# A change to a kernel

A Trainium2 kernel in raw Bass. Each change is traced through the code before it is run; then its result is given, and at the end why.

## The inputs

From the reference program:

~~~python
kernel_name = 'mk_gnn_resnorm_d1_gnn_r32_455fe7'
~~~

The reference program's inputs, by name, type and shape:

~~~text
x: float32 [3125, 128]
src: int32 [53125]
dst: int32 [53125]
L0_gnn_W1: float32 [128, 256]
L0_gnn_as1: float32 [4, 64]
L0_gnn_ad1: float32 [4, 64]
L0_gnn_b1: float32 [256]
L0_gnn_s1W: float32 [128, 256]
L0_gnn_s1b: float32 [256]
L0_gnn_W2: float32 [256, 256]
L0_gnn_as2: float32 [4, 64]
L0_gnn_ad2: float32 [4, 64]
L0_gnn_b2: float32 [256]
L0_gnn_s2W: float32 [256, 256]
L0_gnn_s2b: float32 [256]
L0_gnn_W3: float32 [256, 768]
L0_gnn_as3: float32 [6, 128]
L0_gnn_ad3: float32 [6, 128]
L0_gnn_b3: float32 [128]
L0_gnn_s3W: float32 [256, 128]
L0_gnn_s3b: float32 [128]
~~~

## The kernel

This version passes the check below. Parts that the changes do not touch are left out, as marked.

~~~python
from contextlib import ExitStack
import math
import numpy as np
import concourse.bass as bass
from concourse import mybir
F32 = mybir.dt.float32
I32 = mybir.dt.int32
ALU = mybir.AluOpType
ACT = mybir.ActivationFunctionType
AX = mybir.AxisListType
P = 128
N = 3125
NB = -(-N // P)
NP = NB * P
E = 53125
# ... lines 16 to 18 left out
W = 32
GT = P // W
BN = W - 1
CUTS = 544
CG = 68
# ... lines 24 to 30 left out
BLKS = -(-N // NODES)
XP = N // BLKS
TB = 20
ETILES = BLKS * TB
PAIRS_B = TB // 2
TILES_END = 10
STEP = 17
RING = 3 * STEP
FRONT = P + P // 2
GRID = -(-(E + P // 2) // P)
PW = 21
EXT = 48
RUN = 2 * EXT + P
MW = 2 * (RUN + 1)
CB = 5
CR = CB * TB
NCH = BLKS // CB
# ... lines 48 to 50 left out
LEAD = 2 * P
TRAIL = 12 * P
PADALL = LEAD + E + TRAIL
# ... lines 54 to 57 left out
LEADW = ZW - 4 * PW
# ... lines 59 to 104 left out
def before(of, B):
    return sum(of(b % BLKS) for b in range(B))
def general_path(nc, mem, ps, sem, entered, x, src, dst, params, out):
# ... lines 108 to 127 left out
    edges = sb("edges", [P, 3 * CUTS])
    idx = edges[:, 0:CUTS].bitcast(I32)
# ... lines 130 to 133 left out
    ident = sb("ident", [P, P])
    iota = sb("iota", [P, W])
    spare = sb("spare", [1, 50], I32)
    ones = sb("ones", [1, P])
# ... lines 138 to 194 left out
    def onehots_of(l, par):
        at = 2 * GT * l.H * W + par * l.CT * W
# ... lines 197 to 200 left out
    def ab(l, par):
        if l.number == 2 and par == 1:
            return edges[:, 0:1536]
        at = 1792 + par * l.Q * P
# ... lines 205 to 269 left out
    def give(eng, *names):
        for name in names:
            eng.sem_inc(sem(name), CREDIT[name])
    def give_dma(eng, at, *names):
        for k, name in enumerate(names):
            eng.dma_start(spare[0:1, at + 8 * k:at + 8 * k + 8],
                          src[0:8].unsqueeze(0)).then_inc(sem(name), CREDIT[name])
    def hold(eng, name):
        eng.sem_inc(sem("held"), 1)
# ... lines 279 to 291 left out
    def pipeline(eng, *stages):
        lags = [lag for lag, _ in stages]
        first, end = -(-max(lags) // 2), (NB + min(lags)) // 2
# ... lines 295 to 312 left out
    ACT_LAG, DVE_LAG = 1, 2
    def due(engine, CT, t):
        return [k for k, at in enumerate(STEP_SLOTS[CT][engine]) if at == t]
    def bases(eng, l, c, lag=0):
# ... lines 317 to 323 left out
    def table0_stored(eng):
        eng.wait_ge(sem("features_out"), 32)
        eng.wait_ge(sem("scores_stored"), 32)
        for par in range(2):
            eng.wait_ge(sem(f"xT_out{par}"), after(f"xT_out{par}", 16 * PAIRS[par]))
    def agg_done(eng, l):
        eng.wait_ge(sem("window"), after("window", 4 * (l.tile0 + l.tiles)))
        eng.wait_ge(sem("merged"), after("merged", l.tile0 + l.tiles))
# ... lines 332 to 354 left out
    def cut_pe(pe):
        pe.wait_ge(sem("cut_first"), 1)
        nc.tensor.matmul(ps[0][:, 0:TILES], lhsT=ones[0:1, :], rhs=firstF, start=True, stop=True).then_inc(sem("cut_spread"), 1)
# ... lines 358 to 360 left out
        for k, (name, rows) in enumerate((("cut_edges", cutD), ("cut_edges", cutS), ("cut_factor", cutF))):
            pe.wait_ge(sem(name), 1)
            for g in range(NG8):
                at = ps[2 + k][:, g * CG:(g + 1) * CG] if g < NG8 - 1 else ps[5 + k][:, 0:CG]
                nc.tensor.transpose(at, rows[:, g, :], ident[0:CG, 0:CG]).then_inc(sem("cut_turned"), 1)
        pe.wait_ge(sem("cut_dst"), 2)
        nc.tensor.matmul(ps[0][:, 0:half], lhsT=ones[0:1, :], rhs=cutE[0:1, 0:half], start=True, stop=True).then_inc(sem("cut_firsts"), 1)
        nc.tensor.matmul(ps[1][:, 0:CG], lhsT=ones[0:1, :], rhs=cutE[0:1, half:CUTS], start=True, stop=True).then_inc(sem("cut_firsts"), 1)
# ... lines 369 to 433 left out
    def general_sync(sp):
# ... lines 435 to 438 left out
        for rows, arr in ((srcR, src), (dstR, dst)):
            whole = 3 * TG * P
            left = E - whole
            sp.dma_start(rows[:, 0:3, :], arr[0:whole].rearrange("(g p e) -> p g e", g=3, p=TG)).then_inc(sem("edges_in"), 16)
            sp.dma_start(rows[0:left // P, 3, :], arr[whole:whole + left // P * P].rearrange("(p e) -> p e", e=P)).then_inc(sem("edges_in"), 16)
            sp.dma_start(rows[left // P:left // P + 1, 3, 0:left % P],
                         arr[whole + left // P * P:E].rearrange("(p e) -> p e", p=1)).then_inc(sem("edges_in"), 16)
        sp.wait_ge(sem("nexts_clear"), 1)
        sp.dma_start(nextI[:, 0:3].unsqueeze(2), dst[P:P + 3 * TG * P].rearrange("(g p e) -> p g e", g=3, p=TG)[:, :, 0:1], allow_slow_non_contiguous=True).then_inc(sem("nexts_in"), 16)
        sp.dma_start(nextI[0:TG - 2, 3:4], dst[P * (3 * TG + 1):P * (TILES - 1)].rearrange("(p e) -> p e", e=P)[:, 0:1], allow_slow_non_contiguous=True).then_inc(sem("nexts_in"), 16)
        sp.dma_start(nextI[TG - 2:TG - 1, 3:4], dst[P * (TILES - 1):P * (TILES - 1) + 1].unsqueeze(0), allow_slow_non_contiguous=True).then_inc(sem("nexts_in"), 16)
# ... lines 450 to 459 left out
        for k, rows in enumerate((srcF, dstF, factR)):
            sp.dma_start(rows_d[:, k * P:(k + 1) * P].rearrange("(g p) e -> p g e", p=TG), rows).then_inc(sem("edges_out"), 16)
# ... lines 462 to 465 left out
        def load_tile_scores(l, c, pair, par):
            first = bases(sp, l, c)
# ... lines 468 to 473 left out
            for t in range(l.CT):
                j = t % GT
                sp.dma_start(bblk[j * W:(j + 1) * W, par, t * l.H:(t + 1) * l.H],
                             dtable[l.number][bass.ds(first[t], W), :]).then_inc(sem(f"bwin{par}"), 16)
            for h in range(l.H):
                sp.dma_start(mask[h * l.CT:(h + 1) * l.CT, par, :],
                             masks_d[bass.ds(c * l.CT, l.CT), :]).then_inc(sem(f"mask{par}"), 16)
            sp.dma_start(joins[0:1, par, 0:l.CT], joins_d[0:1, bass.ds(c * l.CT, l.CT)]).then_inc(sem(f"mask{par}"), 16)
            sp.dma_start(arow[0:1, par, 0:l.H * (l.CT + 1)].rearrange("p (h t) -> p h t", h=l.H)[:, :, 1:l.CT + 1],
                         wide(joins_d[1:2, bass.ds(c * l.CT, l.CT)], 1, [1, l.H, l.CT])).then_inc(sem(f"mask{par}"), 16)
        def load_block(l, k, pair, par):
            sp.wait_ge(sem("skip_done"), after("skip_done", NB * l.number + k + 1 - 2))
            hold(sp, "sp")
            sp.dma_start(xT[:, par, 0:l.D].rearrange("p (d n) -> p d n", n=P),
                         xT_d[l.number].rearrange("(d p) n -> p d n", p=P)[:, :, bass.ds(k * P, P)]).then_inc(sem(f"block_in{par}"), 16)
        def load_residual(k, pair, par):
            sp.wait_ge(sem("features"), after("features", NB * 2 + k + 1 - 2))
            hold(sp, "sp")
            sp.dma_start(x0[:, par, :], table[0][bass.ds(k * P, P), 0:P]).then_inc(sem(f"residual_in{par}"), 16)
        def store_rows(s, k, pair, par):
# ... lines 494 to 496 left out
            sp.dma_start(table[s][bass.ds(k * P, P), :], xo[:, par, 0:l.ROW]).then_inc(sem(f"row_out{par}"), 16)
            sp.dma_start(dtable[s][bass.ds(k * P, P), :], bo[:, par, 0:l.H]).then_inc(sem(f"row_out{par}"), 16)
            sp.dma_start(xT_d[s].rearrange("(d p) n -> p d n", p=P)[:, :, bass.ds(k * P, P)],
                         xoT[:, par, 0:l.D].rearrange("p (d n) -> p d n", n=P)).then_inc(sem(f"row_out{par}"), 16)
        def store_transposed(k, pair, par):
            sp.wait_ge(sem("row_copied"), after("row_copied", k + 1))
            hold(sp, "sp")
            sp.dma_start(xT_d[0][:, bass.ds(k * P, P)], xoT[:, par, 0:P]).then_inc(sem(f"xT_out{par}"), 16)
        def load_input(k, pair, par):
            last = isinstance(k, int) and k == NB - 1
            rows = N - (NB - 1) * P if last else P
# ... lines 508 to 511 left out
            sp.dma_start(xo[0:rows, par, 0:P], x[bass.ds(k * P, rows), :]).then_inc(sem(f"input{par}"), 16)
# ... lines 513 to 520 left out
        def layers(plan):
            for l in plan:
# ... lines 523 to 529 left out
                sp.wait_ge(sem("bases_made"), 1)
# ... lines 531 to 558 left out
    def general_gpsimd(pool):
        entered(pool)
        give_dma(pool, 16, "rows0", "rows1")
        pool.memset(ident[:, :], 0.0).then_inc(sem("ident_zero"), 1)
        pool.wait_ge(sem("ident_zero"), 1)
        pool.affine_select(out=ident[:, :], in_=ident[:, :], compare_op=ALU.not_equal, fill=1.0, base=0,
                           pattern=[[-1, P]], channel_multiplier=1).then_inc(sem("ident"), 1)
# ... lines 566 to 575 left out
        def layers(plan):
            for l in plan:
                s = l.number
                rows = g_rows(l)
# ... lines 580 to 584 left out
                def gather(c, pair, par, more):
                    n = l.chunk0 + c
                    T = l.tile0 + c * l.CT
                    pool.wait_ge(sem(f"rows{par}"), after(f"rows{par}", l.slot0 + 16 * l.CT * pair))
                    hold(pool, "pool")
                    pool.tensor_copy(islot[:, par, 0:l.CT], idx[:, bass.ds(c * l.CT, l.CT)]).then_inc(sem("islot"), 1)
                    pool.wait_ge(sem("islot"), n + 1)
                    for t in range(l.CT):
# ... lines 593 to 597 left out
                        ).then_inc(sem(f"rows{par}"), 16)
# ... lines 599 to 601 left out
    def general_scalar(act):
# ... lines 603 to 621 left out
        def layers(plan):
            for l in plan:
                s = l.number
                HT = l.HT
                act.wait_ge(sem("bases_made"), 1)
# ... lines 627 to 661 left out
                def chunk(c, pair, par, more):
                    first = bases(act, l, c, ACT_LAG)
                    for t in range(l.CT):
                        if not (first_chunk(c) and t < ACT_LAG):
                            before = t < ACT_LAG
# ... lines 667 to 677 left out
                def copy_block(k, pair, par):
                    act.wait_ge(sem("heads_done"), after("heads_done", NB * s + k + 1 - 2))
                    hold(act, "act")
                    nc.scalar.activation(ab(l, par)[:, 0:l.Q * P].rearrange("p (q n) -> p q n", n=P),
                                         sums(l)[:, :, bass.ds(k * P, P)], ACT.Copy).then_inc(sem("sums_copied"), 1)
# ... lines 683 to 695 left out
    def general_tensor(pe):
        entered(pe)
        give(pe, "turned", "turned_used", "summed", "heads_done", "skip_done", "row_scored", "row_turned")
        pe.wait_ge(sem("ident"), 1)
        for k, (name, rows) in enumerate((("dst_float", dstF), ("src_float", srcF), ("factors_made", factR))):
            pe.wait_ge(sem(name), 1)
            for g in range(NG4):
                nc.tensor.transpose(ps[k][:, g * TG:(g + 1) * TG], rows[:, g, :], ident[0:TG, 0:TG]).then_inc(sem("edges_turned"), 1)
        pe.wait_ge(sem("ones"), 1)
        pe.wait_ge(sem("dstE"), 1)
        nc.tensor.matmul(ps[3][:, 0:TILES], lhsT=ones[0:1, :], rhs=dstE[0:1, :], start=True, stop=True).then_inc(sem("firsts"), 1)
        nc.tensor.matmul(ps[6][0:1, 0:TILES], lhsT=ident[:, P - 1:P], rhs=dstE, start=True, stop=True).then_inc(sem("firsts"), 1)
# ... lines 708 to 732 left out
        def layers(plan):
            for l in plan:
                s, H, CT, HT = l.number, l.H, l.CT, l.HT
                rows = g_rows(l)
                def turn(c, par, g):
                    pe.wait_ge(sem("turned_copied"), after("turned_copied", pairs_before(l, c, g)))
                    pe.wait_ge(sem("onehots"), pairs_before(l, c, g) + 1)
                    for k in range(2):
                        nc.tensor.transpose(ps[4][:, k * P:k * P + P], onehots_of(l, par)[:, (g + k) * P:(g + k + 1) * P],
                                            ident[:, :]).then_inc(sem("turned"), 1)
# ... lines 743 to 752 left out
                def score_step(step, c, pair, par):
# ... lines 754 to 760 left out
                    elif step == half + 1:
                        pe.wait_ge(sem("scored"), n + 1)
                        hold(pe, "pe")
                        nc.tensor.transpose(ps[6][0:HT, 0:P], scl[:, 0:HT], ident[:, :]).then_inc(sem("score_turned"), 1)
                    elif step == half + 2:
                        pe.wait_ge(sem("segmax"), n + 1)
                        hold(pe, "pe")
                        nc.tensor.transpose(ps[7][0:1, 0:HT], mseg[0:HT, 0:1], ident[0:HT, 0:HT]).then_inc(sem("ends"), 1)
                        nc.tensor.transpose(ps[7][0:1, 128:128 + HT], mseg[0:HT, P - 1:P], ident[0:HT, 0:HT]).then_inc(sem("ends"), 1)
                    elif step == half + 3:
                        pe.wait_ge(sem("running"), n + 1)
                        nc.tensor.matmul(ps[7][0:HT, 256:257], lhsT=rrow[:, 0:HT], rhs=ones[0:1, 0:1], start=True, stop=True).then_inc(sem("spread"), 1)
                        pe.wait_ge(sem("factor"), n + 1)
                        nc.tensor.matmul(ps[7][:, 384:384 + HT], lhsT=ones[0:1, :], rhs=frow[:, 0:HT], start=True, stop=True).then_inc(sem("spread"), 1)
                    else:
                        pe.wait_ge(sem("wT"), n + 1)
                        hold(pe, "pe")
                        nc.tensor.transpose(ps[6][:, 128:128 + HT], wT[0:HT, :], ident[0:HT, 0:HT]).then_inc(sem("weights_turned"), 1)
# ... lines 779 to 806 left out
                for k in range(NB):
                    last = nc.tensor.transpose(ps[7][:, k * H:(k + 1) * H], dm[0:H, k * P:(k + 1) * P], ident[0:H, 0:H])
# ... lines 809 to 811 left out
                def head_products(k, pair, par):
# ... lines 813 to 815 left out
                    for bank, h0, h1 in halves:
                        for h in range(h0, h1):
                            at = (h - h0) * l.C
                            for d in range(l.ND):
                                last = nc.tensor.matmul(ps[bank + par][:, at:at + l.C],
# ... lines 821 to 837 left out
    def general_vector(v):
# ... lines 839 to 859 left out
        v.memset(ones[:, :], 1.0).then_inc(sem("ones"), 1)
# ... lines 861 to 885 left out
        v.tensor_copy(idx[:, 0:TILES], ps[1][:, 0:TILES]).then_inc(sem("idx_made"), 1)
# ... lines 887 to 889 left out
        v.tensor_copy(baseI[:, DVE_LAG:DVE_LAG + TILES], dstE[0:1, :]).then_inc(sem("bases_made"), 1)
        v.wait_ge(sem("firsts"), 2)
# ... lines 892 to 912 left out
        def layers(plan):
            for l in plan:
                s, H, CT, HT, C1 = l.number, l.H, l.CT, l.HT, l.CT + 1
                rows = g_rows(l)
# ... lines 917 to 925 left out
                v.wait_ge(sem("bases_made"), 1)
                def onehots(c, par, g):
                    v.tensor_tensor(onehots_of(l, par)[:, g * P:(g + 2) * P].rearrange("p (t w) -> p t w", w=W),
                                    wide(iota[:, :], 1, [P, 2 * GT, W]),
                                    wide(dloc[:, bass.ds(c * CT + g * GT, 2 * GT)], 2, [P, 2 * GT, W]),
                                    ALU.is_equal).then_inc(sem("onehots"), 1)
                def score_step(step, c, pair, par):
# ... lines 933 to 937 left out
                    elif step == half:
                        v.wait_ge(sem("turned_used"), after("turned_used", l.group0 + (c + 1) * l.GROUPS))
                        v.wait_ge(sem(f"rows{par}"), after(f"rows{par}", l.slot0 + 16 * CT * (pair + 1)))
                        v.tensor_tensor(by_head(sc[:, 0:HT]), rows[:, par * CT:(par + 1) * CT, l.D:l.ROW].rearrange("p t h -> p h t"),
# ... lines 942 to 967 left out
                    elif step == half + 3:
# ... lines 969 to 975 left out
                        v.tensor_tensor(by_head(fdg[0:H, 0:HT]), by_head(fac[0:H, par, 0:HT]),
                                        wide(ident[0:H, 0:H], 2, [H, H, CT]), ALU.mult).then_inc(sem("own_factor"), 1)
# ... lines 978 to 980 left out
                    else:
                        v.wait_ge(sem("weights_turned"), n + 1)
                        v.tensor_tensor(wE[:, par, 0:HT].rearrange("p (t h) -> p t h", h=H),
                                        ps[6][:, 128:128 + HT].rearrange("p (h t) -> p t h", h=H),
                                        wide(factE[:, bass.ds(c * CT, CT)], 2, [P, CT, H]), ALU.mult).then_inc(sem("weights"), 1)
                def weight(c, pair, par, g):
# ... lines 987 to 991 left out
                    for t in range(GT):
                        w = wE[:, par, (g * GT + t) * H:(g * GT + t + 1) * H]
                        last = v.tensor_tensor(weighted_of(l, g)[:, t * H * W:(t + 1) * H * W].rearrange("p (h w) -> p h w", w=W),
# ... lines 995 to 1000 left out
                def merge(T, t, par, at):
# ... lines 1002 to 1004 left out
                    v.tensor_tensor(tmp[:, t % 2, 0:l.Q].rearrange("p (d h) -> p d h", h=H),
                                    sums(l)[:, :, bass.ds(at, 1)].rearrange("p (d h) o -> p d (h o)", h=H),
# ... lines 1007 to 1009 left out
                    v.tensor_tensor(sums(l)[:, :, bass.ds(at, 1)].rearrange("p q o -> p (q o)"), tmp[:, t % 2, 0:l.Q],
                                    z[:, 0:l.QW].rearrange("p (q w) -> p q w", w=W)[:, :, 0], ALU.add).then_inc(sem("merged"), 1)
                def chunk(c, pair, par, more):
                    first = bases(v, l, c, DVE_LAG)
                    for t in range(CT):
# ... lines 1015 to 1021 left out
                        if not (first_chunk(c) and t < DVE_LAG):
                            merge(l.tile0 + c * CT + t - DVE_LAG, (t - DVE_LAG) % CT, par if t >= DVE_LAG else 1 - par, first[t])
# ... lines 1024 to 1056 left out
                def combine(k, pair, par):
# ... lines 1058 to 1063 left out
                    if s < 2:
                        dep(v.tensor_tensor(t1[:, 0:l.HC].rearrange("p (h c) -> p h c", c=l.C),
                                            ps[par][:, 0:l.HC].rearrange("p (h c) -> p h c", c=l.C),
                                            wide(rden[:, bass.ds(k * H, H)], 2, [P, H, l.C]), ALU.mult))
                        v.wait_ge(sem("skip_done"), after("skip_done", eb + 1))
                        v.tensor_tensor(t, t1[:, 0:l.HC], ps[2 + par][:, 0:l.OUT], ALU.add).then_inc(sem("scaled"), 1)
                    else:
                        for half in range(2):
                            last = v.tensor_tensor(t1[:, half * 384:(half + 1) * 384].rearrange("p (h c) -> p h c", c=l.C),
                                                   ps[2 * half + par][:, 0:384].rearrange("p (h c) -> p h c", c=l.C),
                                                   wide(rden[:, bass.ds(k * H + 3 * half, 3)], 2, [P, 3, l.C]), ALU.mult)
# ... lines 1075 to 1081 left out
                def activate(k, pair, par):
# ... lines 1083 to 1090 left out
                    else:
                        y = sums(l)[:, 0, bass.ds(k * P, P)]
# ... lines 1093 to 1100 left out
                        v.tensor_copy(moments[:, bass.ds(k, 1), :].rearrange("p a b -> p (a b)"), moment).then_inc(sem("features"), 1)
# ... lines 1102 to 1119 left out
def fast_path(nc, mem, flag, ps, sem, lsem, x, src, dst, params, out):
    at = [0]
    def sb(shape, dt=F32):
        size = int(np.prod(shape[1:]))
        a = mem[0:shape[0], at[0]:at[0] + size]
        at[0] += size
        assert at[0] <= MEM, at[0]
# ... lines 1127 to 1134 left out
    dst_p, src_p = dram("dst_p", (PADALL,), I32), dram("src_p", (PADALL,), I32)
    mask_d = dram("mask_d", (ETILES, MW))
    dloc_d = dram("dloc_d", (ETILES, P))
# ... lines 1138 to 1145 left out
    wohb = [sb([P, LEADW + TB * 6 * PW]) for _ in range(2)]
    windows0 = at[0]
    oh = [sb([P, TB, PW]) for _ in range(2)]
    oht = [sb([GR, GB, P]) for _ in range(2)]
    gt = [sb([NODES, TB, PW]) for _ in range(2)]
    dlb = [sb([GR, GB, P]) for _ in range(2)]
    mask = [sb([6 * TB, MW]) for _ in range(2)]
    assert at[0] - windows0 >= BLKS * P
    idx = sb([P, ETILES], I32)
    again, dloc, baseB = sb([P, ETILES]), sb([P, ETILES]), sb([P, ETILES])
    baseI = sb([1, BLKS * PAIRS_B], I32)
    ident, iotaF, neg21, ones = sb([P, P]), sb([P, P]), sb([P, PW]), sb([P, P])
    m6, ncol = sb([P, GT5]), sb([P, 1])
    bd, sc0, scl = sb([GR, GB * GT5 * 6]), sb([P, 6 * TB]), sb([P, 6 * (TB + 2)])
    fsc, mseg, expo, wT = (sb([6 * TB, RUN]) for _ in range(4))
    guarded, share, alpha = (sb([6 * TB, P]) for _ in range(3))
# ... lines 1162 to 1169 left out
    colI, negI = sb([P, P], I32), sb([P, PW], I32)
    sI, sF = sb([CR, CR], I32), sb([CR, CR])
    mlow, cols, colw = sb([P, GT5]), sb([CR, 6]), sb([P, 1])
    padD, padS, lead = sb([P, TRAIL // P], I32), sb([P, TRAIL // P], I32), sb([P, LEAD // P], I32)
    base, base0, dfirst, lowest, flags = sb([CR, NCH]), sb([CR, NCH]), sb([CR, NCH]), sb([CR, NCH]), sb([P, 2])
    late, first, final, outside = sb([CR, 1]), sb([CR, 1]), sb([CR, 1]), sb([CR, 2, NCH])
    baseF, gap, gaps, total = sb([1, ETILES]), sb([1, BLKS * PAIRS_B]), sb([1, 2]), sb([1, 2])
    stage0 = sb([P, 2, 256])
    early = [TB * DENSE[0].ROW]
# ... lines 1179 to 1184 left out
    X = by_chunk(scratch(XP, BLKS * 132), 132)
    XI = mem[0:XP, windows0:windows0 + BLKS * P].rearrange("p (k c) -> p k c", c=P)
    dR = by_chunk(scratch(CR, NCH * RUN).bitcast(I32), RUN)
    dRF = by_chunk(scratch(CR, NCH * RUN), RUN)
    mR = by_chunk(scratch(CR, NCH * MW), MW)
    ne = by_chunk(scratch(CR, NCH * (RUN - 1)), RUN - 1)
    rowI, rowF = scratch(1, 6 * CR + GR).bitcast(I32), scratch(1, 6 * CR + GR)
    sR = by_chunk(wohb[0][0:CR, LEADW:LEADW + 640].bitcast(I32), P)
    sRF, dlR = by_chunk(wohb[0][0:CR, LEADW + 640:LEADW + 1280], P), by_chunk(wohb[0][0:CR, LEADW + 1280:LEADW + 1920], P)
    eqR, fR, dR48 = (by_chunk(wohb[1][0:CR, LEADW + k * 640:LEADW + (k + 1) * 640], P) for k in range(3))
# ... lines 1195 to 1204 stand in the diff
        return DVE_STEPS.index(name) + 1
    def slot(B, t):
        return (STEP * (B % BLKS % 3) + t) % RING
    def rows_of(l, B, t0, t1):
        at = slot(B, t0) * l.ROW
        return ring[:, at:at + (t1 - t0) * l.ROW].rearrange("p (t c) -> p t c", c=l.ROW)
    def sums_of(l, B):
        return sumb[B % 2][:, 0:l.Q * SUMW].rearrange("p (q n) -> p q n", n=SUMW)
    def woh_of(l, B):
        return wohb[B % 2][:, LEADW:LEADW + TB * l.H * PW].rearrange("p (t h w) -> p t h w", h=l.H, w=PW)
# ... lines 1215 to 1219 left out
    def scores_of(l):
        return scl[:, 0:l.H * (TB + 2)]
# ... lines 1222 to 1228 left out
    PAIRS0 = [before(pairs, B) for B in range(TOTAL + 1)]
    GROUPS0 = [before(groups, B) for B in range(TOTAL + 1)]
# ... lines 1231 to 1233 left out
        return ps[ZB[(PAIRS0[B] + p) % 4]]
    def z_free(eng, B, p):
        q = PAIRS0[B] + p - 4
        if q >= 0:
            B0 = max(b for b in range(TOTAL) if PAIRS0[b] <= q)
            p0 = q - PAIRS0[B0]
            if p0:
                eng.wait_ge(lsem("col_added"), added(B0, p0))
            else:
                eng.wait_ge(lsem("evacuated"), q + 1)
# ... lines 1244 to 1267 stand in the diff
            sp.wait_ge(sem("X_copied"), c + 1)
            sp.wait_ge(sem("dve_made"), dve_count(f"x_scored{c}"))
            sp.dma_start(feats[0].rearrange("(p k) c -> p k c", k=BLKS)[:, c * CB:(c + 1) * CB, :],
                         X[:, c * CB:(c + 1) * CB, :]).then_inc(sem("feats0_out"), 16)
        sp.wait_ge(sem("dve_made"), dve_count("mask_rows"))
        sp.dma_start(mask_d.rearrange("(c r) e -> r c e", r=CR), mR).then_inc(sem("prep_rows_out"), 16)
        for l in DENSE[1:]:
            w = params[l.number]
            sp.dma_start(Wt[l.number], w["W"].rearrange("(d p) c -> p d c", p=P)).then_inc(sem(f"score_weights{l.number}"), 16)
            for k, name in enumerate(("as", "ad")):
# ... lines 1278 to 1284 left out
    def fast_sp(sp):
        def load_mask(B):
# ... lines 1287 to 1291 left out
            sp.dma_start(mask[B % 2][0:GT5 * groups(i) * l.H, :], wide(mask_d[i * TB:i * TB + GT5 * groups(i), :], 1, [GT5 * groups(i), l.H, MW])).then_inc(lsem(f"mask{B % 2}"), 16)
        def load_locals(B):
# ... lines 1294 to 1298 left out
            for g in range(GB):
                sp.dma_start(dlb[B % 2][:, g, :], wide(dloc_d[i * TB + GT5 * g:i * TB + GT5 * (g + 1), :], 1, [GT5, PW, P])).then_inc(lsem(f"locals{B % 2}"), 16)
# ... lines 1301 to 1345 left out
    def gather_block(pool, B):
        l, i = placed(B)
        for tile in new_tiles(i):
            t = tile + 1 - STEP * i
            if tile + 1 >= RING:
                left = tile + 1 - RING
                reader = left // STEP
                pool.wait_ge(lsem("summed"), PAIRS0[B - i + reader] + (left - STEP * reader) // 2 + 1)
            pool.indirect_dma_start(out=rows_of(l, B, t, t + 1)[:, 0, :], out_offset=None, in_=feats[l.number],
                                    in_offset=bass.IndirectOffsetOnAxis(ap=idx[:, i * TB + t:i * TB + t + 1], axis=0)
                                    ).then_inc(sem(f"rows{B % 3}"), 16)
    def prepare_pool(pool):
        def const(ap, pattern, base=0, channel_multiplier=0):
            pool.iota(ap, pattern=pattern, base=base, channel_multiplier=channel_multiplier).then_inc(sem("iotas"), 1)
        pool.iota(padD, pattern=[[1, TRAIL // P]], base=4000, channel_multiplier=TRAIL // P).then_inc(sem("pads_made"), 1)
        pool.iota(lead, pattern=[[1, LEAD // P]], base=-1000, channel_multiplier=LEAD // P).then_inc(sem("pads_made"), 1)
        const(rowI[:, 0:5 * CR], [[CB * NODES, NCH], [NODES, CB], [0, TB]])
        const(rowI[:, 5 * CR:6 * CR], [[0, CB], [1, TB]])
        const(rowI[:, 6 * CR:6 * CR + GR], [[0, GT5], [1, PW]])
        const(idI, [[1, P]], channel_multiplier=-1)
        const(sI, [[-2, CR // 2], [0, 2]], channel_multiplier=1)
# ... lines 1367 to 1369 left out
        const(negI, [[-1, PW]])
        pool.wait_ge(sem("dve_made"), dve_count("indices_made"))
        pool.wait_ge(sem("feats0_out"), 16 * NCH)
# ... lines 1373 to 1375 left out
    def fast_pool(pool):
        pool.wait_ge(sem("prep_rows_out"), 32)
        pool.wait_ge(sem("dve_made"), dve_count("tables_made"))
        for B in range(1, TOTAL):
            l, i = placed(B)
            if l.number and i == 0:
                for par, count in enumerate(stored(B - 1)):
                    pool.wait_ge(lsem(f"row_stored{par}"), count)
            gather_block(pool, B)
    def prepare_act(act):
        w = params[0]
        load_fifth(act, 0)
        act.dma_start(Wt[0], w["W"].rearrange("(d p) c -> p d c", p=P)).then_inc(sem("score_weights0"), 16)
# ... lines 1389 to 1394 stand in the diff
            n = min(4, BLKS - 4 * k)
            act.wait_ge(sem("pe_prep"), pe_count(f"x_turned{k}"))
            nc.scalar.activation(xT[:, 0, :].rearrange("f (p k) -> f k p", k=BLKS)[:, 4 * k:4 * k + n, :],
                                 ps[5 + k % 2][:, 0:n * XP].rearrange("f (k p) -> f k p", p=XP), ACT.Copy).then_inc(sem("xT_made"), 1)
            if 2 <= k:
                c = k - 2
                nc.scalar.activation(X[:, c * CB:(c + 1) * CB, 0:P], XI[:, c * CB:(c + 1) * CB, :], ACT.Copy).then_inc(sem("X_copied"), 1)
        act.wait_ge(sem("pe_prep"), pe_count("bases_spread"))
        nc.scalar.activation(baseB, ps[1][:, 0:ETILES], ACT.Copy).then_inc(sem("baseB_made"), 1)
    def fast_act(act):
# ... lines 1405 to 1409 left out
        def evacuate(B, p, bases):
# ... lines 1411 to 1417 left out
            else:
                act.wait_ge(lsem("evacuated"), PAIRS0[B] + p)
                o, i_ = sums_of(l, B)[:, :, bass.ds(bases[p] + 1, PW - 1)], z[:, :, :, 1:PW]
# ... lines 1421 to 1446 left out
        act.wait_ge(sem("dve_made"), dve_count("tables_made"))
# ... lines 1448 to 1477 left out
    def prepare_pe(pe):
        pe.wait_ge(sem("dve_made"), dve_count("rows_cast"))
        for k in range(6):
            nc.tensor.matmul(ps[4][0:CR, k:k + 1], lhsT=rowF[0:1, k * CR:(k + 1) * CR], rhs=ones[0:1, 0:1], start=True, stop=True)
        nc.tensor.matmul(ps[4][0:GR, 8:9], lhsT=rowF[0:1, 6 * CR:6 * CR + GR], rhs=ones[0:1, 0:1], start=True, stop=True).then_inc(sem("pe_prep"), 1)
        def turn_x(k):
            n = min(4, BLKS - 4 * k)
            if k < 2:
                pe.wait_ge(sem("x_in0"), 32)
            else:
                pe.wait_ge(sem("x_in1"), 48)
            if k >= 2:
                pe.wait_ge(sem("xT_made"), k - 1)
            for j in range(n):
                last = nc.tensor.transpose(ps[5 + k % 2][:, j * XP:(j + 1) * XP], XI[:, 4 * k + j, :], ident[0:XP, 0:XP])
            last.then_inc(sem("pe_prep"), 1)
        columns = xT[:, 0, :].rearrange("f (p k) -> f k p", k=BLKS)
        def score_x(c):
            pe.wait_ge(sem("xT_made"), (2, 3, 4, 5, 7)[c])
# ... lines 1497 to 1522 stand in the diff
            if c == 4:
                pe.wait_ge(sem("dve_made"), dve_count("x_scored1"))
# ... lines 1525 to 1533 stand in the diff
        last.then_inc(sem("pe_prep"), 1)
    def fast_pe(pe):
        def spread_windows(B):
            l, i = placed(B)
            pe.wait_ge(lsem("node_windows"), B + 1)
            if l.number and i == 0:
                pe.wait_ge(lsem("row_scores"), 2 * BLKS * l.number)
            for g in range(groups(i)):
                last = nc.tensor.matmul(ps[3][0:GR, g * l.H:(g + 1) * l.H], lhsT=gt[B % 2].rearrange("p t w -> p (t w)")[0:nodes(i), g * GR:(g + 1) * GR],
                                        rhs=dnode[l.number % 2][0:nodes(i), i, 0:l.H], start=True, stop=True)
# ... lines 1544 to 1552 left out
        def turn_scores(B):
# ... lines 1554 to 1556 left out
            nc.tensor.matmul(ps[3][0:HT, 32:32 + EXT], lhsT=s[:, 0:HT], rhs=ident[:, P - EXT:P], start=True, stop=True)
            nc.tensor.transpose(ps[3][0:HT, 32 + EXT:32 + EXT + P], s[:, H:H + HT], ident)
            nc.tensor.matmul(ps[3][0:HT, 32 + EXT + P:32 + RUN], lhsT=s[:, 2 * H:2 * H + HT], rhs=ident[:, 0:EXT],
                             start=True, stop=True).then_inc(lsem("scores_turned"), 1)
        def turn_weights(B):
# ... lines 1562 to 1564 left out
            nc.tensor.transpose(ps[4][:, 128:128 + HT], alpha[0:HT, :], ident[0:HT, 0:HT]).then_inc(lsem("weights_back"), 1)
# ... lines 1566 to 1596 left out
        def turn_row(B):
            l, i = placed(B)
            if l.number < 2:
# ... lines 1600 to 1603 left out
                for d in range(2):
                    last = nc.tensor.transpose(ps[6][:, d * NODES:d * NODES + n], rowb[B % 2][0:n, d * P:(d + 1) * P], ident[0:n, 0:n])
# ... lines 1606 to 1615 left out
        pe.wait_ge(sem("dve_made"), dve_count("tables_made"))
# ... lines 1617 to 1664 left out
    def build_windows(v, B, part):
        i = B % BLKS
        if part == 0:
            v.scalar_tensor_tensor(out=gt[B % 2], in0=wide(baseB[0:NODES, i * TB:(i + 1) * TB], 2, [NODES, TB, PW]), scalar=ncol[0:NODES, :],
                                   in1=wide(neg21[0:NODES, :], 1, [NODES, TB, PW]), op0=ALU.subtract, op1=ALU.is_equal).then_inc(lsem("node_windows"), 1)
        elif part == 1:
            if B >= 2:
                v.wait_ge(lsem("weighted"), GROUPS0[B - 1])
            v.tensor_tensor(oh[B % 2], wide(iotaF[:, 0:PW], 1, [P, TB, PW]), wide(dloc[:, i * TB:(i + 1) * TB], 2, [P, TB, PW]),
                            ALU.is_equal).then_inc(lsem("onehots"), 1)
        else:
            v.wait_ge(lsem(f"locals{B % 2}"), 16 * GB * (B // 2 + 1))
            v.tensor_scalar(oht[B % 2], dlb[B % 2], colw[0:GR, :], None, ALU.is_equal).then_inc(lsem("windows_built"), 1)
    def prepare_dve(v):
        v.memset(padS, 0).then_inc(sem("pads_made"), 1)
        link(v, v.memset(ones, 1.0))
        v.wait_ge(sem("iotas"), 3)
        v.tensor_copy(rowF, rowI).then_inc(sem("dve_made"), 1)
        v.wait_ge(sem("iotas"), 9)
        v.tensor_scalar(ident, idI, 0.0, None, ALU.is_equal)
# ... lines 1685 to 1691 stand in the diff
        v.tensor_copy(colw[0:GR, :], ps[4][0:GR, 8:9])
        link(v, v.tensor_copy(cols, ps[4][0:CR, 0:6]))
        v.tensor_scalar(late, cols[:, 5:6], 2.0, None, ALU.is_ge)
        v.tensor_scalar(first, cols[:, 5:6], 0.0, None, ALU.is_equal)
        v.tensor_scalar(final, cols[:, 5:6], float(TB - 1), None, ALU.is_equal)
        v.memset(flags, 0.0)
        v.memset(scl, 0.0)
        v.memset(ring[:, 0:262], 0.0)
        v.memset(wohb[0][:, 0:LEADW], 0.0)
        v.memset(wohb[1][:, 0:LEADW], 0.0)
        v.memset(mR[:, :, 0:1], -BIG)
        v.memset(mR[:, :, RUN:RUN + 1], -BIG)
# ... lines 1704 to 1717 stand in the diff
        v.tensor_scalar(base, base0, late[:, 0:1], None, ALU.mult).then_inc(sem("dve_made"), 1)
        v.wait_ge(sem("dve_made"), dve_count("bases_made"))
        link(v, v.tensor_tensor(lowest, base, cols[:, 0:NCH], ALU.add))
        v.tensor_tensor(dlR, own, wide(lowest, 2, [CR, NCH, P]), ALU.subtract).then_inc(sem("dve_made"), 1)
        link(v, v.tensor_tensor(dR48, own, dRF[:, :, 2 * EXT:2 * EXT + P], ALU.is_equal))
        v.tensor_reduce(flags[0:CR, 0:1], dR48, axis=AX.XY, op=ALU.max)
        v.tensor_tensor(outside[:, 0, :], dRF[:, :, EXT - 1:EXT].rearrange("p c o -> p (c o)"), cols[:, 0:NCH], ALU.is_ge)
        link(v, v.scalar_tensor_tensor(out=outside[:, 1, :], in0=cols[:, 0:NCH], scalar=float(NODES), in1=dRF[:, :, EXT + P:EXT + P + 1].rearrange("p c o -> p (c o)"),
                                       op0=ALU.add, op1=ALU.is_gt))
        v.tensor_scalar(outside[:, 0, :], outside[:, 0, :], first[:, 0:1], None, ALU.mult)
        link(v, v.tensor_scalar(outside[:, 1, :], outside[:, 1, :], final[:, 0:1], None, ALU.mult))
        v.tensor_reduce(flags[0:CR, 1:2], outside, axis=AX.XY, op=ALU.max).then_inc(sem("dve_made"), 1)
        v.wait_ge(sem("pe_prep"), pe_count("base_row"))
        pair_bases = ps[4][0:1, 0:ETILES].rearrange("p (b t) -> p b t", t=2)[:, :, 0]
        v.tensor_copy(baseI, pair_bases)
        v.tensor_copy(baseF, ps[4][0:1, 0:ETILES]).then_inc(sem("dve_made"), 1)
        def x_scored(c):
            v.wait_ge(sem("pe_prep"), pe_count(f"x_scores{c}"))
            v.tensor_copy(X[:, c * CB:(c + 1) * CB, P:P + 4], ps[XBANK[c]][0:XP, 0:4 * CB].rearrange("p (k c) -> p k c", c=4)).then_inc(sem("dve_made"), 1)
        v.wait_ge(sem("dve_made"), dve_count("base_row_kept"))
        nine = baseF.rearrange("p (b t) -> p b t", t=TB)
        gap9 = gap.rearrange("p (b t) -> p b t", t=PAIRS_B)
        end = BLKS - 1
        top = pairs(end) - 1
        v.tensor_tensor(gap9[:, :, 0:PAIRS_B - 1], nine[:, :, 2:TB:2], nine[:, :, 0:TB - 2:2], ALU.subtract)
        link(v, v.tensor_scalar(gap9[:, :, PAIRS_B - 1:PAIRS_B], nine[:, :, TB - 2:TB - 1], -1.0, float(NODES - 1), ALU.mult, ALU.add))
        link(v, v.memset(gap9[:, end:BLKS, top + 1:PAIRS_B], 0.0))
        link(v, v.tensor_scalar(gap9[:, end:BLKS, top:top + 1], nine[:, end:BLKS, 2 * top:2 * top + 1], -1.0, float(nodes(end) - 1), ALU.mult, ALU.add))
        link(v, v.tensor_reduce(gaps[:, 0:1], gap, axis=AX.X, op=ALU.max))
        v.tensor_scalar(gaps[:, 1:2], gaps[:, 0:1], float(PW - 1), None, ALU.is_gt)
        x_scored(0)
        v.wait_ge(sem("pe_prep"), pe_count("flags_summed"))
# ... lines 1750 to 1760 stand in the diff
        link(v, v.tensor_copy(dloc, ps[3][:, 0:ETILES]))
        x_scored(3)
        x_scored(4)
        v.wait_ge(sem("baseB_made"), 1)
        v.wait_ge(sem("pe_prep"), pe_count("node_scores"))
        n = nodes(BLKS - 1)
        v.tensor_copy(dnode[0][:, 0:BLKS - 1, 0:4], ps[7][0:NODES, 128:124 + 4 * BLKS].rearrange("p (b c) -> p b c", c=4))
        v.tensor_copy(dnode[0][0:n, BLKS - 1, 0:4], ps[7][0:n, 124 + 4 * BLKS:128 + 4 * BLKS])
        v.wait_ge(sem("pe_prep"), pe_count("factors_turned"))
        v.tensor_scalar(again, ps[2][:, 0:ETILES], LN2, None, ALU.mult).then_inc(sem("dve_made"), 1)
        v.wait_ge(sem("dve_made"), dve_count("tables_made"))
    def fast_dve(v):
# ... lines 1773 to 1779 left out
        def score(B):
# ... lines 1781 to 1784 left out
            v.wait_ge(sem(f"rows{B % 3}"), rows_landed(B))
            turn = min(T, RING - slot(B, 0))
            for t0, t1 in ((0, turn), (turn, T)):
                if t0 < t1:
                    last = v.tensor_tensor(sc0[:, t0 * l.H:t1 * l.H].rearrange("p (t h) -> p t h", h=l.H), rows_of(l, B, t0, t1)[:, :, l.D:l.ROW],
# ... lines 1790 to 1795 left out
            v.tensor_tensor(scores_of(l)[:, l.H:l.H + HT].rearrange("p (t h) -> p t h", h=l.H), sc0[:, 0:HT].rearrange("p (t h) -> p t h", h=l.H),
                            wide(again[:, i * TB:i * TB + T], 2, [P, T, l.H]), ALU.add).then_inc(lsem("scored"), 1)
        def segment_max(B):
            l, i = placed(B)
            HT = GT5 * groups(i) * l.H
            turned = ps[3][0:HT, 32:32 + RUN]
            v.wait_ge(lsem(f"mask{B % 2}"), 16 * (B // 2 + 1))
            v.wait_ge(lsem("scores_turned"), B + 1)
            v.tensor_tensor_scan(fsc[0:HT, :], mask[B % 2][0:HT, 0:RUN], turned, 0.0, ALU.add, ALU.max).then_inc(lsem("forward"), 1)
            v.wait_ge(lsem("forward"), B + 1)
            v.tensor_tensor_scan(mseg[0:HT, ::-1], mask[B % 2][0:HT, RUN:0:-1], fsc[0:HT, ::-1], 0.0,
# ... lines 1807 to 1809 left out
        def alphas(B):
            l, i = placed(B)
            HT = GT5 * groups(i) * l.H
            own = slice(EXT, EXT + P)
            within = mask[B % 2][0:HT, RUN + 1:MW]
            v.wait_ge(lsem("weights_T"), B + 1)
            v.tensor_tensor_scan(fsc[0:HT, :], within[:, 0:RUN], wT[0:HT, :], 0.0, ALU.mult, ALU.add).then_inc(lsem("summed_forward"), 1)
            v.wait_ge(lsem("summed_forward"), B + 1)
            v.tensor_tensor_scan(mseg[0:HT, RUN - 1:EXT - 1:-1], within[:, RUN:EXT:-1], fsc[0:HT, RUN - 1:EXT - 1:-1], 0.0,
# ... lines 1819 to 1835 left out
        def add_column(B, p, bases):
            l, i = placed(B)
            z = sums_psum(l, bank(B, p))
            c = sums_of(l, B)[:, :, bass.ds(bases[p], 1)].rearrange("p (d h) o -> p d (h o)", h=l.H)
# ... lines 1840 to 1951 left out
    return dve_count("path_known"), {"sync": (prepare_sp, settled_sp, fast_sp), "gpsimd": (prepare_pool, settled_pool, fast_pool), "scalar": (prepare_act, None, fast_act),
            "tensor": (prepare_pe, None, fast_pe), "vector": (prepare_dve, None, fast_dve)}
def build(nc, x, src, dst, params, out):
    ctx = ExitStack()
    with ctx:
        sems = {}
        def sem(name):
            if name not in sems:
                sems[name] = ctx.enter_context(nc.semaphore(name))
            return sems[name]
# ... lines 1962 to 1968 left out
        mem = ctx.enter_context(nc.sbuf_tensor("mem", [P, MEM], F32))
        flag = ctx.enter_context(nc.sbuf_tensor("flag", [1, 1], I32))
        ps = [ctx.enter_context(nc.psum_tensor(f"ps{i}", [P, 512], F32)) for i in range(8)]
        known, fast = fast_path(nc, mem, flag[0:1, 0:1], ps, sem, branch(), x, src, dst, params, out)
        def entered(eng):
            eng.sem_inc(sem("general_entered"), 1)
            eng.wait_ge(sem("general_entered"), 5)
        general = general_path(nc, mem, ps, branch(), entered, x, src, dst, params, out)
        block = ctx.enter_context(nc.Block())
        def run(eng, name):
            prepare, settled, layers = fast[name]
            prepare(eng)
            eng.wait_ge(sem("dve_made"), known)
            _, (irregular,) = nc.values_load_multi_w_load_instructions(
                flag[0:1, 0:1], engines=[eng.engine], min_val=0, max_val=1, skip_runtime_bounds_check_because="the flag is 0 or 1")
            with eng.If(irregular > 0):
                if settled is not None:
                    settled(eng)
                general[name](eng)
            with eng.Else():
                layers(eng)
# ... lines 1990 to 2004 left out
def kernel(**inputs):
# ... lines 2006 to 2013 left out
    x, src, dst = put("x"), put("src"), put("dst")
# ... lines 2015 to 2019 left out
    build(nc, x, src, dst, params, out)
    r = run_bass_kernel_spmd(nc, [arrays], core_ids=[0])
    return r.results[0]["out_0"]
~~~

## The check

Each version is built for the chip and then run in the instruction-level simulator with its race detector on. The run must end, and the outputs must be finite and agree with the reference within bounds. A version can fail by a data race, a semaphore race, a deadlock, NaN or inf, wrong values, a read of memory that it has not written, or a refusal by the build. The simulator fills memory that was never written with NaN and refuses most reads of bytes that still belong to an earlier tile. The race detector takes semaphore waits and drains, with what follows from them, as order. Queue order serves between TensorE's matmuls and transposes, except in the row-tile case below; on another engine it does not order a compute instruction's write after an earlier compute instruction's read, whatever the distance. It also counts as data races, when nothing orders them, two engines on one PSUM bank and 32-partition quadrant, reads included; two matmuls from different row tiles of one tiling mode into one bank and quadrant; and two Pool instructions in which different Q7 cores both read or both write the same 16 partitions, the cores being counted from each operand's start partition. A wait on an engine's compute instruction covers its earlier compute instructions. Most reads of SBUF or PSUM bytes last written under another tensor's name are refused, padding included.

## Change 1, to the kernel above

~~~diff
--- before.py
+++ after.py
@@ -1195,10 +1195,10 @@
     stage = [stage0, sumb[1][:, 0:512].rearrange("p (k c) -> p k c", k=2),
              sumb[0][:, 0:1536].rearrange("p (k c) -> p k c", k=2)]
     prod = sumb[1][:, 512:1280]
-    PE_STEPS = ("columns", "src_turned", "pair_firsts", "base_row", "x_turned0", "x_turned1", "locals_turned", "x_turned2", "bases_spread", "x_scores0",
-                "flags_summed", "x_turned3", "x_scores1", "x_turned4", "x_scores2", "x_turned5", "x_scores3", "x_turned6", "x_scores4", "node_scores", "factors_turned")
-    DVE_STEPS = ("rows_cast", "x_vectors", "src_cast", "firsts", "indices_made", "bases_made", "local_rows", "flags_made", "base_row_kept",
-                 "x_scored0", "path_known", "x_scored1", "mask_rows", "x_scored2", "factor_rows", "x_scored3", "x_scored4", "tables_made")
+    PE_STEPS = ("columns", "x_turned0", "x_turned1", "pair_firsts", "x_turned2", "base_row", "x_scores0", "locals_turned", "flags_summed", "x_turned3",
+                "x_scores1", "x_turned4", "x_scores2", "x_turned5", "src_turned", "x_scores3", "x_turned6", "x_scores4", "node_scores", "bases_spread", "factors_turned")
+    DVE_STEPS = ("rows_cast", "consts_made", "x_vectors", "firsts", "bases_made", "local_rows", "flags_made", "base_row_kept",
+                 "x_scored0", "path_known", "src_cast", "x_scored1", "mask_rows", "x_scored2", "indices_made", "factor_rows", "x_scored3", "x_scored4", "tables_made")
     def pe_count(name):
         return PE_STEPS.index(name) + 1
     def dve_count(name):
@@ -1244,24 +1244,31 @@
     def load_fifth(eng, c):
         eng.dma_start(XI[:, c * CB:(c + 1) * CB, :], x.rearrange("(p k) c -> p k c", k=BLKS)[:, c * CB:(c + 1) * CB, :]
                       ).then_inc(sem("x_in0" if c < 2 else "x_in1"), 16)
-    def load_windows(eng, padded, rows, before, length, name):
+    def load_windows(eng, edges, rows, before, length, first, last, name, pad=0):
         for c in range(NCH):
-            at = STEP * P * CB * c - FRONT + LEAD - before
-            eng.dma_start(rows[:, c, :], bass.AP(padded.tensor, at, [[STEP * P, CB], [P, TB], [1, length]])).then_inc(sem(name), 16)
+            i0, i1 = max(first, CB * c), min(last, CB * (c + 1))
+            if i0 < i1:
+                at = STEP * P * i0 - FRONT - before + pad
+                eng.dma_start(rows[(i0 - CB * c) * TB:(i1 - CB * c) * TB, c, :],
+                              bass.AP(edges.tensor, at, [[STEP * P, i1 - i0], [P, TB], [1, length]])).then_inc(sem(name), 16)
+    def pad_ends(eng, edges, padded, front, trail, name):
+        eng.dma_start(padded[LEAD:LEAD + 20 * P].rearrange("(p e) -> p e", e=20), edges[0:20 * P].rearrange("(p e) -> p e", e=20)).then_inc(sem(name), 16)
+        eng.dma_start(padded[LEAD + 400 * P:LEAD + E].rearrange("(p e) -> p e", e=77), edges[400 * P:E].rearrange("(p e) -> p e", e=77)).then_inc(sem(name), 16)
+        eng.dma_start(padded[LEAD + E:PADALL].rearrange("(p e) -> p e", p=P), trail).then_inc(sem(name), 16)
+        eng.dma_start(padded[0:LEAD].rearrange("(p e) -> p e", p=P), front).then_inc(sem(name), 16)
     def prepare_sp(sp):
-        sp.dma_start(dst_p[LEAD:LEAD + E].rearrange("(p e) -> p e", e=425), dst.rearrange("(p e) -> p e", e=425)).then_inc(sem("dst_padded"), 16)
-        sp.dma_start(src_p[LEAD:LEAD + E].rearrange("(p e) -> p e", e=425), src.rearrange("(p e) -> p e", e=425)).then_inc(sem("src_padded"), 16)
+        load_fifth(sp, 1)
+        load_windows(sp, dst, dR, EXT, RUN, 1, BLKS - 1, "dst_rows")
+        load_fifth(sp, 3)
         sp.wait_ge(sem("pads_made"), 3)
-        sp.dma_start(dst_p[LEAD + E:PADALL].rearrange("(p e) -> p e", p=P), padD).then_inc(sem("dst_padded"), 16)
-        sp.dma_start(dst_p[0:LEAD].rearrange("(p e) -> p e", p=P), lead).then_inc(sem("dst_padded"), 16)
-        sp.dma_start(src_p[LEAD + E:PADALL].rearrange("(p e) -> p e", p=P), padS).then_inc(sem("src_padded"), 16)
-        sp.dma_start(src_p[0:LEAD].rearrange("(p e) -> p e", p=P), padS[:, 0:LEAD // P]).then_inc(sem("src_padded"), 16)
-        load_fifth(sp, 1)
-        load_fifth(sp, 3)
-        sp.wait_ge(sem("dst_padded"), 48)
-        load_windows(sp, dst_p, dR, EXT, RUN, "dst_rows")
-        sp.wait_ge(sem("src_padded"), 48)
-        load_windows(sp, src_p, sR, 0, P, "src_rows")
+        pad_ends(sp, dst, dst_p, lead, padD, "dst_padded")
+        pad_ends(sp, src, src_p, padS[:, 0:LEAD // P], padS, "src_padded")
+        sp.wait_ge(sem("dst_padded"), 64)
+        for i in (0, BLKS - 1):
+            load_windows(sp, dst_p, dR, EXT, RUN, i, i + 1, "dst_rows", LEAD)
+        sp.wait_ge(sem("src_padded"), 64)
+        for i in (0, BLKS - 1):
+            load_windows(sp, src_p, sR, 0, P, i, i + 1, "src_rows", LEAD)
         sp.wait_ge(sem("dve_made"), dve_count("local_rows"))
         sp.dma_start(dloc_d.rearrange("(c r) e -> r c e", r=CR), dlR).then_inc(sem("prep_rows_out"), 16)
         for c in range(NCH):
@@ -1389,6 +1396,7 @@
         for k, name in enumerate(("as", "ad")):
             act.dma_start(stage[0][:, k, :], w[name].rearrange("h c -> (h c)").unsqueeze(0).broadcast_to([P, 256])
                           ).then_inc(sem("score_weights0"), 16)
+        load_windows(act, src, sR, 0, P, 1, BLKS - 1, "src_rows")
         load_fifth(act, 2)
         load_fifth(act, 4)
         for k in range(7):
@@ -1497,26 +1505,23 @@
             for k in range(CB):
                 last = nc.tensor.matmul(ps[XBANK[c]][0:XP, 4 * k:4 * k + 4], lhsT=columns[:, c * CB + k, :], rhs=vv[0][:, 0, 0:4], start=True, stop=True)
             last.then_inc(sem("pe_prep"), 1)
-        pe.wait_ge(sem("dve_made"), dve_count("src_cast"))
-        for c in range(NCH):
-            last = nc.tensor.transpose(ps[2][:, c * CR:(c + 1) * CR], sRF[:, c, :], ident[0:CR, 0:CR])
-        last.then_inc(sem("pe_prep"), 1)
+        pe.wait_ge(sem("dve_made"), dve_count("consts_made"))
+        turn_x(0)
+        turn_x(1)
         pe.wait_ge(sem("dve_made"), dve_count("firsts"))
         nc.tensor.matmul(ps[4][0:CR, 16:16 + NCH], lhsT=sF, rhs=dfirst, start=True, stop=True).then_inc(sem("pe_prep"), 1)
+        turn_x(2)
         pe.wait_ge(sem("dve_made"), dve_count("bases_made"))
         for c in range(NCH):
             last = nc.tensor.matmul(ps[4][0:1, c * CR:(c + 1) * CR], lhsT=base[:, c:c + 1], rhs=ident[0:CR, 0:CR], start=True, stop=True)
         last.then_inc(sem("pe_prep"), 1)
-        turn_x(0)
-        turn_x(1)
+        pe.wait_ge(sem("dve_made"), dve_count("x_vectors"))
+        score_x(0)
         pe.wait_ge(sem("dve_made"), dve_count("local_rows"))
         for c in range(NCH):
             last = nc.tensor.transpose(ps[3][:, c * CR:(c + 1) * CR], dlR[:, c, :], ident[0:CR, 0:CR])
         last.then_inc(sem("pe_prep"), 1)
-        turn_x(2)
         pe.wait_ge(sem("dve_made"), dve_count("base_row_kept"))
-        nc.tensor.matmul(ps[1][:, 0:ETILES], lhsT=ones[0:1, :], rhs=baseF, start=True, stop=True).then_inc(sem("pe_prep"), 1)
-        score_x(0)
         nc.tensor.matmul(ps[3][0:1, 504:506], lhsT=ones[:, 0:1], rhs=flags, start=True, stop=True).then_inc(sem("pe_prep"), 1)
         turn_x(3)
         for c in range(1, NCH):
@@ -1525,9 +1530,16 @@
             score_x(c)
             if c < 4:
                 turn_x(c + 3)
+            if c == 2:
+                pe.wait_ge(sem("dve_made"), dve_count("src_cast"))
+                for k in range(NCH):
+                    last = nc.tensor.transpose(ps[1][:, k * CR:(k + 1) * CR], sRF[:, k, :], ident[0:CR, 0:CR])
+                last.then_inc(sem("pe_prep"), 1)
         for b in range(BLKS):
             last = nc.tensor.matmul(ps[7][0:nodes(b), 128 + 4 * b:132 + 4 * b], lhsT=xT[:, 0, b * NODES:b * NODES + nodes(b)], rhs=vv[0][:, 0, 4:8], start=True, stop=True)
         last.then_inc(sem("pe_prep"), 1)
+        pe.wait_ge(sem("dve_made"), dve_count("indices_made"))
+        nc.tensor.matmul(ps[1][:, 0:ETILES], lhsT=ones[0:1, :], rhs=baseF, start=True, stop=True).then_inc(sem("pe_prep"), 1)
         pe.wait_ge(sem("dve_made"), dve_count("factor_rows"))
         for c in range(NCH):
             last = nc.tensor.transpose(ps[2][:, c * CR:(c + 1) * CR], fR[:, c, :], ident[0:CR, 0:CR])
@@ -1685,7 +1697,7 @@
         v.tensor_scalar(sF, sI, 0.0, None, ALU.is_equal)
         v.tensor_copy(ncol, pI)
         v.tensor_copy(iotaF, colI)
-        v.tensor_copy(neg21, negI)
+        v.tensor_copy(neg21, negI).then_inc(sem("dve_made"), 1)
         link(v, v.tensor_scalar(mlow, mI, 0.0, None, ALU.is_ge))
         v.scalar_tensor_tensor(out=m6, in0=mI, scalar=float(PW - 1), in1=mlow, op0=ALU.is_le, op1=ALU.mult)
         v.wait_ge(sem("pe_prep"), pe_count("columns"))
@@ -1704,14 +1716,10 @@
         v.memset(mR[:, :, RUN + 1:RUN + 2], 0.0)
         link(v, v.memset(mR[:, :, MW - 1:MW], 0.0))
         score_vectors(v, DENSE[0]).then_inc(sem("dve_made"), 1)
-        v.wait_ge(sem("src_rows"), 16 * NCH)
-        v.tensor_copy(sRF, sR).then_inc(sem("dve_made"), 1)
-        v.wait_ge(sem("dst_rows"), 16 * NCH)
+        v.wait_ge(sem("dst_rows"), 16 * (NCH + 2))
         link(v, v.tensor_copy(dRF, dR))
         own = dRF[:, :, EXT:EXT + P]
         v.tensor_copy(dfirst, dRF[:, :, EXT:EXT + 1].rearrange("p c o -> p (c o)")).then_inc(sem("dve_made"), 1)
-        v.wait_ge(sem("pe_prep"), pe_count("src_turned"))
-        v.tensor_copy(idx, ps[2][:, 0:ETILES]).then_inc(sem("dve_made"), 1)
         v.wait_ge(sem("pe_prep"), pe_count("pair_firsts"))
         link(v, v.tensor_tensor(base0, ps[4][0:CR, 16:16 + NCH], cols[:, 0:NCH], ALU.subtract))
         link(v, v.tensor_scalar(base0, base0, 0.0, float(NODES), ALU.max, ALU.min))
@@ -1750,11 +1758,15 @@
         link(v, v.tensor_reduce(total[:, 0:1], ps[3][0:1, 504:506], axis=AX.X, op=ALU.add))
         link(v, v.tensor_tensor(total[:, 1:2], total[:, 0:1], gaps[:, 1:2], ALU.add))
         v.tensor_scalar(flag, total[:, 1:2], 0.0, None, ALU.is_gt).then_inc(sem("dve_made"), 1)
+        v.wait_ge(sem("src_rows"), 16 * (NCH + 2))
+        v.tensor_copy(sRF, sR).then_inc(sem("dve_made"), 1)
         link(v, v.tensor_tensor(ne, dRF[:, :, 0:RUN - 1], dRF[:, :, 1:RUN], ALU.not_equal))
         x_scored(1)
         v.tensor_scalar(mR[:, :, 1:RUN], ne, -BIG, None, ALU.mult)
         v.tensor_scalar(mR[:, :, RUN + 2:MW - 1], ne, -1.0, 1.0, ALU.mult, ALU.add).then_inc(sem("dve_made"), 1)
         x_scored(2)
+        v.wait_ge(sem("pe_prep"), pe_count("src_turned"))
+        v.tensor_copy(idx, ps[1][:, 0:ETILES]).then_inc(sem("dve_made"), 1)
         link(v, v.tensor_tensor(eqR, sRF, own, ALU.is_equal))
         v.tensor_tensor(fR, eqR, ne[:, :, EXT:EXT + P], ALU.mult).then_inc(sem("dve_made"), 1)
         v.wait_ge(sem("pe_prep"), pe_count("locals_turned"))
~~~

### Trace

1. The diff in order.
 - `PE_STEPS` and `DVE_STEPS` are reordered, and `consts_made` is added.
 - `load_windows` takes a block range `first..last` and a `pad`. `pad_ends` fills only the ends of `dst_p` and `src_p`.
 - `prepare_sp` reads interior dst windows straight from `dst` and the two end blocks from the padded copy.
 - `prepare_act` issues the interior src windows.
 - `prepare_pe` moves `turn_x(0..2)`, `score_x(0)`, `src_turned` (now `ps[1]`, after c == 2) and `bases_spread` (`ps[1]`, after node scores).
 - `prepare_dve` increments on `neg21`, moves `src_cast` after `path_known`, moves `idx` after `x_scored2`, and changes the row counts to `16 * (NCH + 2)`.

2. Do the PE names match issue order? The code gives: columns, x_turned0, x_turned1, pair_firsts, x_turned2, base_row, x_scores0, locals_turned, flags_summed, x_turned3. The loop then gives x_scores1, x_turned4, x_scores2, x_turned5, src_turned, x_scores3, x_turned6, x_scores4. Last come node_scores, bases_spread and factors_turned. All 21 agree with the tuple.

3. Do the DVE names match? rows_cast, consts_made (`neg21`), x_vectors, firsts, bases_made, local_rows, flags_made, base_row_kept, x_scored0, path_known, src_cast, x_scored1, mask_rows, x_scored2, indices_made, factor_rows, x_scored3, x_scored4, tables_made. The order is the tuple's. Each increments `dve_made` once.

4. Window bounds. `XP = N // BLKS` with 5 chunks of `CB = 5` gives BLKS = 25; STEP*P = 2176.
 - dst block 1 starts at 2176 - 192 - 48 = 1936, not negative.
 - Block 23 starts at 50048 - 240 = 49808. Its last tile ends at 49808 + 2432 + 224 = 52464, below 53125.
 - src uses `before` 0 and length 128, which lies inside the same span.

5. Are all rows filled? For first = 1, last = 24: c = 0 has blocks 1..4, rows 20:100. c = 1 to 3 have all 100 rows. c = 4 has blocks 20..23, rows 0:80. That is five DMAs. Block 0 fills rows 0:20 of c = 0 and block 24 rows 80:100 of c = 4. The total is 7 DMAs, 112 = `16 * (NCH + 2)`, and the destinations are disjoint. Since 112 is the full sum, no subset of increments meets the wait early, even with `src_rows` raised from two queues.

6. Do the end windows read unwritten padding? Block 0 dst starts at -240 + 256 = 16 and ends at 16 + 2432 + 224 = 2672. `pad_ends` writes 0:256 from `front` and 256:2816 from `edges`. Block 24 starts at 52224 - 240 + 256 = 52240, and the second copy starts at 256 + 51200 = 51456. It ends at 54896, below PADALL = 256 + 53125 + 1536 = 54917. The second copy has 1925 = 25 * 77 elements, so its rearrange divides. The trail is 128 * 12 and the lead 128 * 2. Four DMAs raise each padded semaphore to 64, the value waited for, so the DRAM read follows the write by completion.

7. Is `bass.AP(edges.tensor, ...)` legal on `dst` and `src`? Both take `.rearrange` in the old code, as `dst_p` takes slicing and `.tensor`. The body of `put` is left out. The shape [4, 20, L] against [80, L] has the form of the old [5, 20, L] against [100, L]. Partition starts of 20 and 80 occur only on DMA destinations.

8. PE: removing `src_cast` takes away the order on `ident`. `consts_made` is raised by the `neg21` copy, which comes after `ident` and `sF` on the same engine, so the wait covers both. `turn_x(0)` and `turn_x(1)` write ps[5] and ps[6]. `turn_x(2)` waits for `xT_made` 1, so the ACT read of ps[5] is done.

9. `xT` can now be written by ACT before `score_vectors` ends, since x_turned0 no longer follows `bases_made`. Does `xT` alias the staging? `stage0` is its own `sb`, and `prod` lies in `sumb[1]`. The allocation of `xT` is left out, and nothing printed makes them overlap. Writes to `X` start at k = 2, and x_turned2 lies behind the PE wait for `firsts`, after x_vectors.

10. Bank 4. DVE reads columns before `firsts`; pair_firsts follows that wait. DVE reads columns 16:21 before `bases_made`; base_row follows that one. `score_x(0)` now runs before the wait for `base_row_kept`, while DVE reads base_row from `ps[4]`. If `XBANK[0]` were 4, this would be a conflict. The table is left out. ps[2] stays clean for x_scores2, because src_turned now uses ps[1]. No printed line sets `XBANK[0]` to 4.

11. Bank 1. src_turned writes ps[1], and DVE copies `idx` from it and raises `indices_made`. bases_spread waits for that, and ACT reads only after bases_spread. Could an `XBANK` entry be 1? In the old order bases_spread preceded every `score_x`, and ACT read it at the end. A score there would have destroyed it, so bank 1 is free of scores.

12. Banks 2 and 3. factors_turned waits for `factor_rows`, which follows x_scored2. flags_summed writes ps[3] after `base_row_kept`; DVE reads ps[3] for the flags after it, and `prepare_pe` writes ps[3] no more. The locals in columns 0:500 are not touched by columns 504:506. The Trainium skill's PSUM page says a `first_mm` matmul clears bits and not data.

13. Deadlock. DVE at indices_made needs src_turned, which needs src_cast, x_scores2 and x_turned5. x_turned5 needs `xT_made` 4, which ACT gives after x_turned3. None of these needs indices_made. bases_spread needs indices_made, ACT's `baseB` needs bases_spread, and DVE waits for `baseB_made` only after factor_rows, x_scored3 and x_scored4. c == 4 needs x_scored1, which follows src_cast. src_rows needs SP's end windows, issued before SP's first `dve_made` wait. No cycle appears.

14. DVE ordering. The skill's VectorE page says a same-engine read-after-write needs a semaphore. `sRF` is written, then `link` on `ne` follows and covers it before `eqR` reads it. `base0` reads `cols`, already linked. Pool waits for `indices_made` before the gathers read `idx`, and for `feats0_out` as well.

15. The irregular branch starts after each engine's whole prepare, and `entered` joins five engines. DVE has then waited out `src_rows` and `dst_rows`, so no early window load lands late.

16. Weighing: all counts, bounds and name orders close. The riskiest new access is `score_x(0)` beside DVE's read of base_row in bank 4, resting on the unseen `XBANK`; next is ps[1]'s double use, closed by `pe.wait_ge(sem("dve_made"), dve_count("indices_made"))`. The forecast is a pass.

Verdict before the run: it passes the check (chance of passing: 79 in 100).

### Result

The version passed the check.

## Why change 1 passed

A near version failed with a data race:

~~~text
RaceCondition: Single-core race (core 0)
READ(mem) without proper synchronization with prior op WRITE(mem) which is DVE instruction #4, but this READ is only synchronized with DVE instructions through #3.
Prior Instruction I-36483 : DVE TensorScalarPtr wait:S[iotas]>=9 out=[dt.float32@mem_set+40174:[[53180, 128], [1, 128]]] in=[dt.int32@mem_set+44825:[[53180, 128], [1, 128]], 0] op0=AluOpType.is_equal reverse0=False op1=AluOpType.bypass reverse1=False apply_transpose=False is_tensor_scalar_addr=False is_scalar_tensor_tensor=False is_tensor_tensor_scan=False negate_second_output=False 
[cut]
~~~

From that version to this one:

~~~diff
--- before.py
+++ after.py
@@ -1198,5 +1198,5 @@
     PE_STEPS = ("columns", "x_turned0", "x_turned1", "pair_firsts", "x_turned2", "base_row", "x_scores0", "locals_turned", "flags_summed", "x_turned3",
                 "x_scores1", "x_turned4", "x_scores2", "x_turned5", "src_turned", "x_scores3", "x_turned6", "x_scores4", "node_scores", "bases_spread", "factors_turned")
-    DVE_STEPS = ("rows_cast", "x_vectors", "firsts", "bases_made", "local_rows", "flags_made", "base_row_kept",
+    DVE_STEPS = ("rows_cast", "consts_made", "x_vectors", "firsts", "bases_made", "local_rows", "flags_made", "base_row_kept",
                  "x_scored0", "path_known", "src_cast", "x_scored1", "mask_rows", "x_scored2", "indices_made", "factor_rows", "x_scored3", "x_scored4", "tables_made")
     def pe_count(name):
@@ -1506,4 +1506,5 @@
                 last = nc.tensor.matmul(ps[XBANK[c]][0:XP, 4 * k:4 * k + 4], lhsT=columns[:, c * CB + k, :], rhs=vv[0][:, 0, 0:4], start=True, stop=True)
             last.then_inc(sem("pe_prep"), 1)
+        pe.wait_ge(sem("dve_made"), dve_count("consts_made"))
         turn_x(0)
         turn_x(1)
@@ -1515,4 +1516,5 @@
             last = nc.tensor.matmul(ps[4][0:1, c * CR:(c + 1) * CR], lhsT=base[:, c:c + 1], rhs=ident[0:CR, 0:CR], start=True, stop=True)
         last.then_inc(sem("pe_prep"), 1)
+        pe.wait_ge(sem("dve_made"), dve_count("x_vectors"))
         score_x(0)
         pe.wait_ge(sem("dve_made"), dve_count("local_rows"))
@@ -1696,5 +1698,5 @@
         v.tensor_copy(ncol, pI)
         v.tensor_copy(iotaF, colI)
-        v.tensor_copy(neg21, negI)
+        v.tensor_copy(neg21, negI).then_inc(sem("dve_made"), 1)
         link(v, v.tensor_scalar(mlow, mI, 0.0, None, ALU.is_ge))
         v.scalar_tensor_tensor(out=m6, in0=mI, scalar=float(PW - 1), in1=mlow, op0=ALU.is_le, op1=ALU.mult)
~~~

`turn_x(0)` and `turn_x(1)` now come early on the PE queue, and their transposes read `ident`, which DVE writes with `v.tensor_scalar(ident, idI, 0.0, None, ALU.is_equal)`. In the passing kernel `pe.wait_ge(sem("dve_made"), dve_count("src_cast"))` came before any transpose and so covered that write. This change moves that wait far down the queue.

The replacement is `pe.wait_ge(sem("dve_made"), dve_count("consts_made"))`, raised by the `neg21` copy, which follows `ident` on DVE. By the check's rule, a wait on an engine's compute instruction covers its earlier compute instructions.

The near version has neither the `consts_made` step nor that wait. Of the DVE steps, its PE had waited only for `rows_cast` when it reached `turn_x(0)`. The other added wait, for `x_vectors`, stands behind the PE's wait for `bases_made`, a later DVE step, so it adds no order. The message says the read is synchronized only through DVE instruction #3, and that the prior write is #4, a [128, 128] `is_equal` against 0 with `wait:S[iotas]>=9`. Counting `padS`, `ones`, `rowF`, `ident` puts `rowF` third and `ident` fourth. The printed part does not name the reader; the first transpose of `turn_x(0)` is likely. The rule comes from the check and the message. A chip running the near version: not run.

The trace in hindsight. The forecast was right. Step 8 decided it: it saw that moving `src_cast` removes the order on `ident`, and that `consts_made` restores it. Step 16 ranked bank 4 as the riskiest place instead of `ident`. Steps 10 and 12 rested on the left-out `XBANK`, step 9 on the left-out allocation of `xT`, step 7 on `put`, and step 14 on the left-out body of `link`. The pass settles these for the checker: no bank conflict from `score_x(0)` beside the base row, and no reported overlap of `xT` with staging. It settles nothing about the chip.

To carry over. When a wait is moved later on a queue, list every constant that it also covered, such as an identity operand of transposes, and check that each reader now ahead of it has another wait on the writer.
